# A change to a kernel

A Trainium2 kernel in raw Bass. Each change is traced through the code before it is run; then its result is given, and at the end why.

## The inputs

From the reference program:

~~~python
kernel_name = 'mk_hybrid_d2_jaxref_r8_33ad2d'
~~~

The reference program's inputs, by name, type and shape:

~~~text
L0_attn_a_x: float32 [4, 512, 256]
L0_attn_a_Wqkv: float32 [768, 256]
L0_attn_a_b_qkv: float32 [768]
L0_attn_a_Wout: float32 [256, 256]
L0_attn_a_b_out: float32 [256]
L0_ffn_W_q: float32 [256, 128]
L0_ffn_keys: float32 [2, 64, 64]
L0_ffn_down_embed: float32 [512, 256]
L0_ffn_up_embed: float32 [512, 256]
L0_ffn_gate_w: float32 [256, 1024]
L0_ffn_up_w: float32 [256, 1024]
L0_ffn_down_w: float32 [1024, 256]
L1_attn_a_W_q: float32 [256, 256]
L1_attn_a_W_k: float32 [256, 64]
L1_attn_a_W_v: float32 [256, 64]
L1_attn_a_W_o: float32 [256, 256]
L1_attn_b_W_act: float32 [256, 512]
L1_attn_b_W_val: float32 [256, 256]
L1_attn_b_W_rec: float32 [256, 512]
L1_ffn_w_gate: float32 [256, 1024]
L1_ffn_w_up: float32 [256, 1024]
L1_ffn_w_down: float32 [1024, 256]
~~~

## The kernel

This version passes the check below. Parts that the changes do not touch are left out, as marked.

~~~python
from contextlib import ExitStack
import concourse.bass as bass
import numpy as np
from concourse import mybir
F32 = mybir.dt.float32
F32R = mybir.dt.float32r
BF16 = mybir.dt.bfloat16
I32 = mybir.dt.int32
U32 = mybir.dt.uint32
ALU = mybir.AluOpType
ACT = mybir.ActivationFunctionType
AX = mybir.AxisListType.X
P = 128
B = 4
T = 512
NT = T // P
D = 256
DC = D // P
HEADS = 16
HD = D // HEADS
EPS = 1e-5
INTER = 1024
FC = INTER // P
EXPERTS = 512
EC = EXPERTS // P
NKEYS = 64
TOPK = 8
LOWKEYS = EXPERTS // NKEYS
BIG = 1e30
RSQRT_SEED = float(0x5F3759DF)
class Chain:
    def __init__(self, eng, sem, per):
        self.eng, self.sem, self.per = eng, sem, per
    def start(self, rnd):
        self.base, self.n = rnd * self.per, 0
    def resume(self, rnd):
        self.base = rnd * self.per
    def do(self, ins):
        self.n += 1
        return ins.then_inc(self.sem, 1)
    def sync(self):
        self.eng.wait_ge(self.sem, self.base + self.n)
    def hold(self):
        self.sync()
        self.eng.sem_inc(self.sem, 1)
        self.n += 1
    def step(self, ins):
        self.do(ins)
        self.sync()
    def end(self):
        assert self.n == self.per, (self.n, self.per)
class Scope:
    def __init__(self, nc, name, stack, pool=None):
        self.nc, self.name, self.stack, self.pool = nc, name, stack, pool
    def sb(self, name, shape, dt=F32):
        return self.stack.enter_context(self.nc.sbuf_tensor(f"{self.name}_{name}", shape, dt))
    def sem(self, name):
        if self.pool is None:
            return self.stack.enter_context(self.nc.semaphore(f"{self.name}_{name}"))
        self.pool.append(self.nc.alloc_semaphore(name=f"{self.name}_{name}"))
        return self.pool[-1]
class NormBuffers:
    STEPS = 2 * NT + 1 + 3 + 9
    @staticmethod
    def steps(tiles):
        return 2 * tiles + 1 + 3 + 9
    def __init__(self, s, tiles=NT):
        self.tiles = tiles
        self.stats = s.sb("stats", [P, tiles, 6])
        self.mv = s.sb("mv", [P, tiles, 2])
        self.var = s.sb("var", [P, tiles])
        self.half = s.sb("half", [P, tiles], I32)
# ... lines 73 to 85 left out
    for _ in range(3):
# ... lines 87 to 89 left out
def norm_apply(dve, x, b, nb, xn, first=0):
    for t in range(NT):
        last = dve.tensor_scalar(xn[:, t, :], x[:, 4 * b + t, :], nb.mv[:, first + t, 0:1], nb.y[:, first + t:first + t + 1],
                                 ALU.subtract, ALU.mult)
    return last
def transpose_row(pe, ps, bank, xn, ident):
    for c in range(DC):
        for t in range(NT):
            last = pe.transpose(ps[:, bank + c, t * P:(t + 1) * P], xn[:, t, c * P:(c + 1) * P], ident[:, :])
    return last
class Halves:
    def __init__(self, high, low):
        self.high, self.low = high, low
def products(a, b):
    return [(a.high, b.high), (a.high, b.low), (a.low, b.high)]
def normalise_rows(nc, name, g, xT, cut, queries=None, cut_first=(), load_later=()):
    x, ps, ident = g["x"], g["ps"], g["ident"]
    with ExitStack() as stack:
        s = Scope(nc, name, stack, g["to_clear"])
        nb = NormBuffers(s, B * NT)
        xn = s.sb("xn", [P, 2, NT, D])
        dve_steps = s.sem("dve_steps")
        xn_ready, transposed, xh_ready, xl_ready = s.sem("xn_ready"), s.sem("transposed"), s.sem("xh_ready"), s.sem("xl_ready")
        high_ready, cut_done = s.sem("high_ready"), s.sem("cut_done")
        first_in, all_in = s.sem("first_in"), s.sem("all_in")
        whole = {id(w): s.sb(f"w{k}", w.shape) for k, (w, _) in enumerate([*cut_first, *cut])}
        if queries:
            wq, kb, scores = queries
            qT = s.sb("qT", [P, T])
            q_ready, qt_ready, r_ready, r_free = s.sem("q_ready"), s.sem("qt_ready"), s.sem("r_ready"), s.sem("r_free")
        block = stack.enter_context(nc.Block())
        if cut or cut_first:
            @block.sync
            def _(sp):
                for w, _ in cut_first:
                    sp.dma_start(whole[id(w)][:], w).then_inc(first_in, 16)
                for w, _ in cut:
                    sp.dma_start(whole[id(w)][:], w).then_inc(all_in, 16)
                for dst, src, sem in load_later:
                    sp.dma_start(dst, src).then_inc(sem, 16)
        if cut:
            @block.gpsimd
            def _(pool):
                for k, (w, parts) in enumerate(cut):
                    if k % 2 == 1:
                        pool.wait_ge(high_ready, len(cut_first) + k + 1)
                        pool.tensor_tensor(parts.low[:], whole[id(w)][:], parts.high[:], ALU.subtract).then_inc(cut_done, 1)
# ... lines 137 to 146 left out
            def take(b):
                dve.wait_ge(xh_ready, b + 1)
                dve.tensor_tensor(xT.low[:, :, b, :], ps[:, 4 * (b % 2):4 * (b % 2) + DC, :], xT.high[:, :, b, :], ALU.subtract).then_inc(xl_ready, 1)
# ... lines 150 to 200 left out
            def high_row(b):
                act.wait_ge(transposed, b + 1)
                act.activation(xT.high[:, :, b, :], ps[:, 4 * (b % 2):4 * (b % 2) + DC, :], ACT.Copy).then_inc(xh_ready, 1)
            def copy_scores(b):
                act.wait_ge(q_ready, b + 1)
                act.activation(qT[:, :], ps[:, 2, :], ACT.Copy).then_inc(qt_ready, 1)
                act.wait_ge(r_ready, b + 1)
                act.activation(scores[:, bass.ds(4 * b, NT), :], ps[:, 3, :].rearrange("p (t k) -> p t k", t=NT),
                               ACT.Copy).then_inc(r_free, 1)
# ... lines 210 to 220 left out
def sparse_feed_forward(nc, name, g, w_gate, w_up, w_down, cut, out=None):
    x, ps = g["x"], g["ps"]
    with ExitStack() as outer:
        so = Scope(nc, name, outer)
        xT = Halves(so.sb("xh", [P, DC, B, T], F32R), so.sb("xl", [P, DC, B, T], F32R))
        normalise_rows(nc, name + "n", g, xT, cut)
        stack = outer.enter_context(ExitStack())
        s = Scope(nc, name + "m", stack)
        sg = s.sb("silu", [P, 2, T])
# ... lines 230 to 236 left out
        silu_done, prod_done, mag_done = s.sem("silu_done"), s.sem("prod_done"), s.sem("mag_done")
        sel_done, high_done, low_done = s.sem("sel_done"), s.sem("high_done"), s.sem("low_done")
        down_done, x_done = s.sem("down_done"), s.sem("x_done")
        sel_steps = s.sem("sel_steps")
        stored, sp_waits = s.sem("stored"), s.sem("sp_waits")
        block = stack.enter_context(nc.Block())
        if out is not None:
            @block.sync
            def _(sp):
                with sp.Fori(0, B) as b:
                    sp.wait_ge(x_done, b + 3)
                    sp.sem_inc(sp_waits, 1)
                    sp.dma_start(out[:, bass.ds(4 * b, NT), :], x[:, bass.ds(4 * b, NT), :]).then_inc(stored, 16)
                sp.wait_ge(stored, 16 * B)
        @block.tensor
        def _(pe):
            pe.sem_inc(down_done, 2)
            def gate_up(b, half):
                for r in range(4):
# ... lines 256 to 258 left out
                    pe.wait_ge(silu_done, n + 1)
# ... lines 260 to 264 left out
                    pe.wait_ge(prod_done, n + 1)
# ... lines 266 to 270 left out
            def down(b, half):
                m = 2 * b + half
                if half == 0:
                    pe.wait_ge(x_done, b + 1)
                for r in range(4):
                    j = 4 * half + r
                    pe.wait_ge(low_done, 4 * m + r + 9)
# ... lines 278 to 282 left out
                last.then_inc(down_done, 1)
# ... lines 284 to 293 left out
        def _(act):
            act.sem_inc(silu_done, 2)
            def high_parts(m, half):
                act.wait_ge(sel_done, m + 3)
                act.wait_ge(down_done, m + 1)
                for r in range(4):
                    act.activation(kept.high[:, 4 * half + r, :], h[:, 4 * half + r, :], ACT.Copy).then_inc(high_done, 1)
            def half_chunks(b, half):
                m = 2 * b + half
                for r in range(4):
                    n = 4 * m + r
                    act.wait_ge(gate_ready, n + 1)
                    act.wait_ge(prod_done, n + 1)
                    act.activation(sg[:, r % 2, :], ps[:, 2 * (r % 2), :], ACT.Silu).then_inc(silu_done, 1)
                    act.wait_ge(prod_done, n + 3)
# ... lines 309 to 321 left out
        def _(pool):
            pool.sem_inc(low_done, 8)
            with pool.Fori(0, B) as b:
                for j in range(FC):
                    pool.wait_ge(high_done, FC * b + j + 1)
                    pool.tensor_tensor(kept.low[:, j, :], h[:, j, :], kept.high[:, j, :], ALU.subtract).then_inc(low_done, 1)
        @block.vector
        def _(dve):
            dve.sem_inc(prod_done, 2)
            dve.sem_inc(sel_done, 2)
            dve.sem_inc(x_done, 2)
            c = Chain(dve, sel_steps, 18)
            def product(b, half, r):
                m = 2 * b + half
                n = 4 * m + r
                dve.wait_ge(silu_done, n + 3)
                dve.wait_ge(up_ready, n + 1)
                dve.wait_ge(low_done, n + 1)
                dve.tensor_tensor(h[:, 4 * half + r, :], sg[:, r % 2, :], ps[:, 2 * (r % 2) + 1, :],
                                  ALU.mult).then_inc(prod_done, 1)
            def select(b, half, part):
# ... lines 343 to 358 left out
                if part == 2:
# ... lines 360 to 364 left out
                    dve.sem_inc(sel_done, 1)
            def add_to_x(b):
                dve.wait_ge(down_done, 2 * b + 4)
                for k in range(2):
                    xk = x[:, bass.ds(4 * b + 2 * k, 2), :]
                    last = dve.tensor_tensor(xk, xk, ps[:, 4 + 2 * (b % 2) + k, :].rearrange("p (t d) -> p t d", t=2), ALU.add)
                last.then_inc(x_done, 1)
# ... lines 372 to 384 left out
            half_chunks(B - 1, 1, (B - 1, 0))
            select(B - 1, 1, 0)
            select(B - 1, 1, 1)
# ... lines 388 to 449 stand in the diff
                            last = pe.matmul(ps[:, bank + 1, :], wp[:, c, f0:f0 + P], xp[:, c, b, :],
                                             start=c == 0 and k == 0, stop=c == DC - 1 and k == 2)
                else:
                    wt = wts[:, :, :, :].rearrange("p u i j -> p u (i j)")
                    for u in range(U):
                        last = pe.transpose(ps[:, bank + 1, u * P:(u + 1) * P], wt[:, u, (j - FC) * P:(j - FC + 1) * P],
# ... lines 456 to 526 stand in the diff
                else:
                    ins = dve.tensor_tensor(h[:, j % RING, :].rearrange("f (s p r) -> f s r p", s=2, r=2),
                                            sg[:, j % 2, :].rearrange("f (s p r) -> f s r p", s=2, r=2),
                                            ps[:, 2 * (j % 2) + 1, :].rearrange("f (s r p) -> f s r p", s=2, r=2),
                                            ALU.mult)
                    ins.then_inc(prod_done, 1)
            def wide(ap, shape, axis):
                return ap.unsqueeze(axis).broadcast_to(shape)
# ... lines 535 to 542 stand in the diff
                        c.do(dve.max(ty[:, u, :], sy[:, u, :]))
                    c.sync()
                    c.do(dve.tensor_tensor(pair[:, :, :, :], wide(tx[:, :, :], [P, U, K8, K8], 3),
                                           wide(ty[:, :, :], [P, U, K8, K8], 2), ALU.add))
# ... lines 547 to 554 left out
                if part == 2:
# ... lines 556 to 562 left out
                    c.sync()
                    dve.sem_inc(arg_ready, 1)
                if part == 3:
                    c.do(dve.tensor_tensor(pick[:, :, :, :], rest[:, :, :, :], pair[:, :, :, :], ALU.is_lt))
                    c.do(dve.tensor_copy(ixf[:, :, :], ix[:, :, :]))
                    c.do(dve.tensor_copy(iyf[:, :, :], iy[:, :, :]))
                    c.sync()
                    c.do(dve.reduce_sum(picks[:, :, :], pick[:, :, :, :], AX))
                    c.do(dve.tensor_tensor(hot_x[:, :, :, :], wide(ixf[:, :, :], [P, U, LOWKEYS, K8], 2),
                                           iota[:, 0:LOWKEYS].unsqueeze(1).unsqueeze(3).broadcast_to([P, U, LOWKEYS, K8]),
                                           ALU.is_equal))
                    c.do(dve.tensor_tensor(hot_y[:, :, :, :], wide(iyf[:, :, :], [P, U, NKEYS, K8], 2),
                                           iota[:, :].unsqueeze(1).unsqueeze(3).broadcast_to([P, U, NKEYS, K8]),
                                           ALU.is_equal))
                    c.sync()
                if part == 4:
                    c.do(dve.tensor_tensor(hot_y[:, :, :, :].rearrange("p u j b -> p (u j) b"),
                                           hot_y[:, :, :, :].rearrange("p u j b -> p (u j) b"),
                                           rankw[:, :].unsqueeze(1).broadcast_to([P, U * NKEYS, K8]), ALU.mult))
                    c.do(dve.tensor_tensor(hot_x[:, :, :, :], hot_x[:, :, :, :], wide(picks[:, :, :], [P, U, LOWKEYS, K8], 2),
                                           ALU.mult))
                    c.sync()
                    c.do(dve.reduce_sum(rank[:, :, :], hot_y[:, :, :, :], AX))
                    c.do(dve.reduce_sum(need[:, :, :], hot_x[:, :, :, :], AX))
                    c.sync()
                if part == 5:
                    dve.wait_ge(exp_done, b + 1)
                    c.step(dve.tensor_tensor(rest[:, :, :, :].rearrange("p u a b -> p u (a b)"), ex[:, :, PR],
                                             pick[:, :, :, :].rearrange("p u a b -> p u (a b)"), ALU.mult))
                    c.step(dve.reduce_sum(mass[:, :, :], rest[:, :, :, :], AX))
                    c.step(dve.reduce_sum(zsum[:, :], mass[:, :, :], AX))
# ... lines 594 to 604 left out
                if part == 7:
                    c.step(dve.scalar_tensor_tensor(wts[:, :, :, :], dense[:, :, :, :], K8 + 0.5, wts[:, :, :, :],
                                                    ALU.is_gt, ALU.mult))
                    lastw = wts[:, :, LOWKEYS - 1, NKEYS - 1]
# ... lines 609 to 643 stand in the diff
        self.turns, self.in_bank = {}, {}
    def add(self, job, bank, engine):
        self.number[job] = len(self.number) + 1
        self.bank[job] = bank
        self.turns[engine] = self.turns.get(engine, 0) + 1
        self.freed_by[job], self.count[job] = engine, self.turns[engine]
        self.before[job] = self.in_bank.get(bank)
        self.in_bank[bank] = job
def attention(nc, name, g, w, causal, load_first=(), load_rest=(), load_later=()):
    x, ps, ident, identb = g["x"], g["ps"], g["ident"], g["identb"]
    KH = HEADS if causal else 4
    KT = KH // 2
# ... lines 656 to 660 left out
    STEPS = UNITS * NT
    LAG, PVLAG = 7, 1
    RING = PVLAG + 2
    SC, CTX, MISC = 4, 6, 7
    CHUNKS = ["q0", "k0", "q1", "k1"] if causal else ["q0", "k0", "q1"]
    NCH = len(CHUNKS)
# ... lines 667 to 670 left out
    early, at = [], [([], []) for _ in range(STEPS + LAG + PVLAG + 7)]
    def projections(b):
        for k, ch in enumerate(CHUNKS):
            parts = ["plain"] if causal else ["plain", "swapped"]
# ... lines 675 to 718 left out
    for both in at:
        for half in both:
# ... lines 721 to 723 left out
    with ExitStack() as stack:
        s = Scope(nc, name, stack, g["to_clear"])
        nb0, nb = NormBuffers(Scope(nc, name + "_first", stack), NT), NormBuffers(s, (B - 1) * NT)
        minus = s.sb("minus", [P, (B - 1) * NT])
        xn = s.sb("xn", [P, NT, D])
        xT = Halves(s.sb("xh", [P, DC, T], F32R), s.sb("xl", [P, DC, T], F32R))
        names = ["wq", "wk", "wv"] if causal else ["wq", "wq2", "wk", "wk2", "wv"]
        cut = {n: Halves(s.sb(n + "_high", w[n].shape, F32R), s.sb(n + "_low", w[n].shape, F32R)) for n in names}
        part = Halves(s.sb("part_high", [P, NCH, T], F32R), s.sb("part_low", [P, NCH, T], F32R))
        qs, ks = s.sb("qs", [P, 2, HEADS // 2, T], F32R), s.sb("ks", [P, 2, KT, T], F32R)
# ... lines 734 to 746 left out
        norm0_steps, norm_steps, den_steps = s.sem("norm0_steps"), s.sem("norm_steps"), s.sem("den_steps")
        stats_ready, xn_ready, w_high, w_low = s.sem("stats_ready"), s.sem("xn_ready"), s.sem("w_high"), s.sem("w_low")
        filled, const_ready, const_loaded = s.sem("filled"), s.sem("const_ready"), s.sem("const_loaded")
        ready, free = s.sem("ready"), {"dve": s.sem("free_dve"), "act": s.sem("free_act")}
        xh_ready, high_ready, low_ready = s.sem("xh_ready"), s.sem("high_ready"), s.sem("low_ready")
# ... lines 752 to 755 left out
        ctx_out, x_done, biased = s.sem("ctx_out"), s.sem("x_done"), s.sem("biased")
        x0_in, first_in, rest_in = s.sem("x0_in"), s.sem("first_in"), s.sem("rest_in")
        block = stack.enter_context(nc.Block())
        loads = [16 * 6 * sum(ch[1] == str(half) for ch in CHUNKS) for half in range(2)]
# ... lines 760 to 762 left out
        def wait_weights(eng, sem, n):
            if causal:
                eng.wait_ge(sem, n)
            else:
                eng.wait_ge(g["arrived"]["att1"], g["loads"]["att1"])
# ... lines 768 to 846 left out
            def rows(b, c):
                bank = take_bank(("rows", b, c))
                pe.wait_ge(xn_ready, b + 1)
                for t in range(NT):
                    last = pe.transpose(bank[:, t * P:(t + 1) * P], xn[:, t, c * P:(c + 1) * P], ident[:, :])
                last.then_inc(ready, 1)
# ... lines 853 to 1005 left out
            def rows(b, c):
                act.wait_ge(ready, jobs.number[("rows", b, c)])
                if b > 0 and c == 0:
                    job = ("values", b - 1, VJ - 1)
                    act.wait_ge(ready, jobs.number[job])
                act.activation(xT.high[:, c, :], ps[:, jobs.bank[("rows", b, c)], :], ACT.Copy).then_inc(xh_ready, 1)
# ... lines 1012 to 1109 left out
            def normalise(b):
                pool.wait_ge(stats_ready, 1)
                pool.wait_ge(ready, jobs.number[("rows", b - 1, DC - 1)])
                for t in range(NT):
                    c = NT * (b - 1) + t
                    last = pool.tensor_scalar(xn[:, t, :], x[:, 4 * b + t, :], minus[:, c:c + 1], nb.y[:, c:c + 1],
                                              ALU.add, ALU.mult)
                last.then_inc(xn_ready, 1)
# ... lines 1118 to 1146 left out
            def rows(b, c):
                job = ("rows", b, c)
                dve.wait_ge(xh_ready, DC * b + c + 1)
                dve.tensor_tensor(xT.low[:, c, :], ps[:, jobs.bank[job], :], xT.high[:, c, :], ALU.subtract).then_inc(free["dve"], 1)
# ... lines 1151 to 1245 left out
    x, ps, ident = g["x"], g["ps"], g["ident"]
    with ExitStack() as stack:
        s = Scope(nc, name, stack, g["to_clear"])
        nb = NormBuffers(s)
        xn = s.sb("xn", [P, NT, D])
        xT = s.sb("xT", [P, DC, T])
# ... lines 1252 to 1255 left out
        norm_steps, soft_steps = s.sem("norm_steps"), s.sem("soft_steps")
        xn_ready, e_ready, tr_ready, xt_ready = s.sem("xn_ready"), s.sem("e_ready"), s.sem("tr_ready"), s.sem("xt_ready")
        max_ready, exp_done, att_ready, at_ready = s.sem("max_ready"), s.sem("exp_done"), s.sem("att_ready"), s.sem("at_ready")
        attt_ready, out_ready, x_done = s.sem("attt_ready"), s.sem("out_ready"), s.sem("x_done")
        block = stack.enter_context(nc.Block())
# ... lines 1261 to 1315 left out
            def normalise(b):
                cn.start(b)
                norm_stats(dve, cn, g, b, nb)
                cn.end()
            def add_to_x(b):
                dve.wait_ge(out_ready, b + 1)
                xb = x[:, bass.ds(4 * b, NT), :]
                dve.tensor_tensor(xb, xb, ps[:, 4:6, :].rearrange("p k (t d) -> p (k t) d", t=2), ALU.add).then_inc(x_done, 1)
# ... lines 1324 to 1347 left out
def gated_scan(nc, name, g, w_act, w_val, w_rec, key):
    x, ps, ident = g["x"], g["ps"], g["ident"]
    with ExitStack() as outer:
        so = Scope(nc, name, outer)
# ... lines 1352 to 1354 left out
        with ExitStack() as stack:
            s = Scope(nc, name + "g", stack)
            nb = NormBuffers(s)
            xn = s.sb("xn", [P, NT, D])
            xT = s.sb("xT", [P, DC, T + 1])
# ... lines 1360 to 1363 left out
            norm_steps, z_steps = s.sem("norm_steps"), s.sem("z_steps")
            zero_done = s.sem("zero_done")
            xn_ready, transposed, xt_ready = s.sem("xn_ready"), s.sem("transposed"), s.sem("xt_ready")
# ... lines 1367 to 1420 left out
            def _(dve):
# ... lines 1422 to 1424 left out
                def normalise(b):
                    cn.start(b)
                    norm_stats(dve, cn, g, b, nb)
                    cn.end()
                def gates(b):
# ... lines 1430 to 1442 left out
                    dve.tensor_tensor(zz[:, :, b, :], z[:, :, :], rpeak[:, :].unsqueeze(1).broadcast_to([P, 2, T]),
                                      ALU.mult).then_inc(z_done, 1)
                    dve.wait_ge(z_done, b + 2)
                normalise(0)
                norm_apply(dve, x, 0, nb, xn).then_inc(xn_ready, 1)
                with dve.Fori(1, B) as b:
                    normalise(b)
                    dve.wait_ge(transposed, b)
                    norm_apply(dve, x, b, nb, xn).then_inc(xn_ready, 1)
                    gates(b - 1)
                gates(B - 1)
        with ExitStack() as stack:
# ... lines 1455 to 1459 left out
            taken, prefix_done, kv_ready, out_ready, x_done = s.sem("taken"), s.sem("prefix_done"), s.sem("kv_ready"), s.sem("out_ready"), s.sem("x_done")
# ... lines 1461 to 1465 left out
            def _(dve):
# ... lines 1467 to 1496 left out
                dve.sem_inc(taken, 2)
                cr = Chain(dve, row_steps, 6)
                co = Chain(dve, out_steps, 1)
                def finish(b):
# ... lines 1501 to 1505 left out
                    dve.sem_inc(prefix_done, 1)
                def add_to_x(b, r):
                    dve.wait_ge(out_ready, b + 1 + 2)
                    co.start(b)
                    co.step(dve.tensor_tensor(prod[:, :], ps[:, 2 * r:2 * r + 2, :].rearrange("p b n -> p (b n)"), r4[:, b, :], ALU.mult))
                    dve.sem_inc(taken, 1)
                    xb = x[:, bass.ds(4 * b, NT), :]
                    dve.tensor_tensor(xb, xb, prod[:, :].rearrange("p (t d) -> p t d", t=NT), ALU.add).then_inc(x_done, 1)
                    dve.wait_ge(x_done, b + 1)
# ... lines 1515 to 1523 left out
            def _(act):
                act.sem_inc(out_ready, 2)
                with act.Fori(0, B // 2) as i:
                    for r in range(2):
                        b = 2 * i + r
                        act.wait_ge(prefix_done, b + 1)
                        act.wait_ge(out_ready, b + 1)
                        act.activation(kv[:, r, :, :], zz[:, :, b, :], ACT.Copy).then_inc(kv_ready, 1)
            @block.tensor
            def _(pe):
# ... lines 1534 to 1543 left out
def stages(nc, a, out):
    with ExitStack() as stack:
        def place(names, into):
            return {n: into.enter_context(nc.sbuf_tensor("sb_" + n, list(a[n].shape), a[n].dtype)) for n in names}
        x = stack.enter_context(nc.sbuf_tensor("x", [P, B * NT, D], F32))
        ps = stack.enter_context(nc.psum_tensor("ps", [P, 8, T], F32))
        common = ["ident", "identb", "iota", "rankw"]
        att0 = ["a0_wq", "a0_wk", "a0_bqk", "a0_wv", "a0_bv", "a0_bias", "a0_mask_qk", "a0_mask_kq", "a0_wo", "a0_bo"]
        ffn0 = ["f0_gate", "f0_up", "f0_down", "f0_de", "f0_ue"]
        att1 = ["a1_wq", "a1_wq2", "a1_wk", "a1_wk2", "a1_wv", "a1_wo", "a1_cosq", "a1_sinq", "a1_cosk", "a1_sink"]
        ffn1 = ["f1_gate", "f1_up", "f1_down"]
        scan = ["s_act", "s_rec", "s_val"]
        sb, loads = {}, {}
        sb.update(place([*common, "f0_kb"], stack))
        def place_halves(names, into):
            return {n: Halves(*(into.enter_context(nc.sbuf_tensor(f"{n}_{part}", list(a[n].shape), F32R))
                                for part in ("high", "low"))) for n in names}
        def clear_semaphores():
            nc.clear_and_free_semaphores(g["to_clear"])
# ... lines 1563 to 1565 left out
        arrived = {key: stack.enter_context(nc.semaphore("arrived_" + key)) for key in ("router", "att1", "scan")}
        def loading(names, key):
            loads[key] = 16 * len(names)
            return [(sb[n][:], a[n], arrived[key]) for n in names]
        g = dict(x=x, to_clear=[], ps=ps, arrived=arrived, loads=loads, ident=sb["ident"], identb=sb["identb"],
                 iota=sb["iota"], rankw=sb["rankw"])
        with ExitStack() as first:
# ... lines 1573 to 1575 left out
            attention(nc, "attn0", g, w_of("a0_", att0), True,
                      [(x[:, 0:NT, :], a["x"][:, 0:NT, :]), *[(sb[n][:], a[n]) for n in first_names]],
                      [*[(sb[n][:], a[n]) for n in rest_names], (x[:, NT:, :], a["x"][:, NT:, :])],
                      loading(["iota", "rankw", "f0_kb"], "router"))
        sb.update(place(att1, stack))
# ... lines 1581 to 1590 stand in the diff
        with nc.Block() as block:
            @block.sync
            def _(sp):
                for dst, src, sem in loading(scan, "scan"):
                    sp.dma_start(dst, src).then_inc(sem, 16)
        attention(nc, "attn1", g, w_of("a1_", att1), False)
        halves = place_halves(ffn1, stack)
# ... lines 1598 to 1600 left out
def bf16_bits(v):
    bits = v.astype(np.float32).view(np.uint32)
    bits = (bits + 0x7FFF + ((bits >> 16) & 1)) & np.uint32(0xFFFF0000)
    return (bits >> 16).astype(np.uint16)
# ... lines 1605 to 1608 left out
def shape_constants():
# ... lines 1610 to 1615 left out
    for which, heads in (("q", HEADS // 2), ("k", 4)):
        d = head_rows(heads) % HD
        sign = np.where(d % 2 == 0, -1.0, 1.0)
        turn["a1_cos" + which] = np.cos(angles).T[d // 2].astype(np.float32)
        turn["a1_sin" + which] = (np.sin(angles).T[d // 2] * sign[:, None]).astype(np.float32)
    return {
# ... lines 1622 to 1629 stand in the diff
    return np.ascontiguousarray(w.reshape(w.shape[0] // P, P, w.shape[1]).transpose(1, 0, 2))
def swapped(w):
    return w.reshape(w.shape[0], -1, 2)[:, :, ::-1].reshape(w.shape)
def laid_out(v):
    half = INTER // 2
    member = np.array([4 * (P * hf + p) + r for hf in range(2) for r in range(4) for p in range(P)])
    paired = np.array([2 * p + part for part in range(2) for p in range(P)])
    kb = np.zeros((P, B, P), np.float32)
# ... lines 1638 to 1644 left out
    return {
        "x": np.ascontiguousarray(v["L0_attn_a_x"].reshape(B * NT, P, D).transpose(1, 0, 2)),
        "a0_wq": rows(wqkv[:, 0:D][:, order]), "a0_wk": rows(wqkv[:, D:2 * D][:, order]), "a0_wv": rows(wqkv[:, 2 * D:]),
        "a0_bqk": np.ascontiguousarray(np.stack([bq[:P], bk[:P], bq[P:], bk[P:]], 1)), "a0_bv": np.tile(bqkv[2 * D:], (P, 1)),
        "a0_wo": rows(v["L0_attn_a_Wout"].T), "a0_bo": np.tile(v["L0_attn_a_b_out"], (P, 1)),
# ... lines 1650 to 1675 left out
~~~

## The check

Each version is built for the chip and then run in the instruction-level simulator with its race detector on. The run must end, and the outputs must be finite and agree with the reference within bounds. A version can fail by a data race, a semaphore race, a deadlock, NaN or inf, wrong values, a read of memory that it has not written, or a refusal by the build. The simulator fills memory that was never written with NaN and refuses most reads of bytes that still belong to an earlier tile. The race detector takes semaphore waits and drains, with what follows from them, as order. Queue order serves between TensorE's matmuls and transposes, except in the row-tile case below; on another engine it does not order a compute instruction's write after an earlier compute instruction's read, whatever the distance. It also counts as data races, when nothing orders them, two engines on one PSUM bank and 32-partition quadrant, reads included; two matmuls from different row tiles of one tiling mode into one bank and quadrant; and two Pool instructions in which different Q7 cores both read or both write the same 16 partitions, the cores being counted from each operand's start partition. A wait on an engine's compute instruction covers its earlier compute instructions. Most reads of SBUF or PSUM bytes last written under another tensor's name are refused, padding included.

## Change 1, to the kernel above

~~~diff
--- before.py
+++ after.py
@@ -388,62 +388,138 @@
             add_to_x(B - 2)
             select(B - 1, 1, 2)
             add_to_x(B - 1)
-def expert_feed_forward(nc, name, g, w, cut, cut_first, load_later=()):
-    w_gate, w_up, w_down, w_de, w_ue = (w[n] for n in ("gate", "up", "down", "de", "ue"))
+def at_least(eng, sem, n):
+    if n > 0:
+        eng.wait_ge(sem, n)
+def tile_stats(dve, c, x, tiles, nb):
+    for k, t in enumerate(tiles):
+        c.do(dve.bn_stats(nb.stats[:, k, :], x[:, t, :]))
+    c.hold()
+    for k in range(len(tiles)):
+        c.do(dve.bn_aggr(nb.mv[:, k, :], nb.stats[:, k, :]))
+    c.sync()
+    c.step(dve.tensor_scalar(nb.var[:, :], nb.mv[:, :, 1], EPS, None, ALU.add))
+    c.step(dve.tensor_scalar(nb.half[:, :], nb.var[:, :].bitcast(I32), 1, None, ALU.logical_shift_right))
+    c.step(dve.tensor_scalar(nb.y[:, :].bitcast(I32), nb.half[:, :], -1.0, RSQRT_SEED, ALU.mult, ALU.add))
+    for _ in range(3):
+        c.step(dve.tensor_tensor(nb.t[:, :], nb.y[:, :], nb.y[:, :], ALU.mult))
+        c.step(dve.scalar_tensor_tensor(nb.t[:, :], nb.t[:, :], -0.5, nb.var[:, :], ALU.mult, ALU.mult))
+        c.step(dve.scalar_tensor_tensor(nb.y[:, :], nb.t[:, :], 1.5, nb.y[:, :], ALU.add, ALU.mult))
+    c.end()
+def expert_feed_forward(nc, name, g, w, sources=None, load_later=()):
+    w_gate, w_up, w_down, w_de, w_ue, wq, kb = (w[n] for n in ("gate", "up", "down", "de", "ue", "wq", "kb"))
     x, ps, ident = g["x"], g["ps"], g["ident"]
-    with ExitStack() as outer:
-        so = Scope(nc, name, outer)
-        xT = Halves(so.sb("xh", [P, DC, B, T], F32R), so.sb("xl", [P, DC, B, T], F32R))
-        scores = so.sb("scores", [P, B * NT, P])
-        normalise_rows(nc, name + "n", g, xT, cut, (w["wq"], w["kb"], scores), cut_first, load_later)
-        stack = outer.enter_context(ExitStack())
-        s = Scope(nc, name + "m", stack, g["to_clear"])
-        NCH = FC + EC
-        U = NT
-        K8 = TOPK
+    ROWS = [0, 2, 1, 3]
+    ROW_BANK = [4, 6, 6, 4]
+    NCH = FC + EC
+    U = NT
+    K8 = TOPK
+    RING, LAG = 4, 3
+    CHUNKS = B * NCH
+    with ExitStack() as stack:
+        s = Scope(nc, name, stack, g["to_clear"])
+        xT = Halves(s.sb("xh", [P, DC, B, T], F32R), s.sb("xl", [P, DC, B, T], F32R))
+        scores = s.sb("scores", [P, B * NT, P])
+        nb = [NormBuffers(Scope(nc, f"{name}_norm{i}", stack), 2 * NT) for i in range(2)]
+        minus = s.sb("minus", [P, 2 * NT])
+        xn = s.sb("xn", [P, 2, NT, D])
         sg = s.sb("silu", [P, 2, T])
-        RING, LAG = 4, 3
+        q_row = s.sb("qT", [P, T])
+        qT = [q_row, sg[:, 1, :], q_row, q_row]
         h = s.sb("h", [P, RING, T])
         hc = Halves(s.sb("h_high", [P, RING, T], F32R), s.sb("h_low", [P, RING, T], F32R))
         sx, sy = s.sb("sx", [P, U, NKEYS]), s.sb("sy", [P, U, NKEYS])
         tx, ty, ts = s.sb("tx", [P, U, K8]), s.sb("ty", [P, U, K8]), s.sb("ts", [P, U, K8])
         ix, iy = s.sb("ix", [P, U, K8], U32), s.sb("iy", [P, U, K8], U32)
-        ixf, iyf = s.sb("ixf", [P, U, K8]), s.sb("iyf", [P, U, K8])
+        ixf, iyf = s.sb("ixf", [P, U, K8], BF16), s.sb("iyf", [P, U, K8], BF16)
         pair, rest = s.sb("pair", [P, U, K8, K8]), s.sb("rest", [P, U, K8, K8])
         pick = s.sb("pick", [P, U, K8, K8])
         arg = s.sb("arg", [P, U, LOWKEYS + NKEYS + K8 * K8])
         ex = s.sb("ex", [P, U, LOWKEYS + NKEYS + K8 * K8])
-        picks, mass = s.sb("picks", [P, U, K8]), s.sb("mass", [P, U, K8])
+        picks, mass = s.sb("picks", [P, U, K8], BF16), s.sb("mass", [P, U, K8])
         zsum, rz, hi = s.sb("zsum", [P, U]), s.sb("rz", [P, U]), s.sb("hi", [P, U])
-        hot_x = s.sb("hot_x", [P, U, LOWKEYS, K8])
-        need = s.sb("need", [P, U, LOWKEYS])
-        hot_y = s.sb("hot_y", [P, U, NKEYS, K8])
-        rank = s.sb("rank", [P, U, NKEYS])
-        dense, wts = s.sb("dense", [P, U, LOWKEYS, NKEYS]), s.sb("wts", [P, U, LOWKEYS, NKEYS])
+        hot_x = s.sb("hot_x", [P, U, LOWKEYS, K8], BF16)
+        need = s.sb("need", [P, U, LOWKEYS], BF16)
+        hot_y = s.sb("hot_y", [P, U, NKEYS, K8], BF16)
+        rank = s.sb("rank", [P, U, NKEYS], BF16)
+        dense, wts = s.sb("dense", [P, U, LOWKEYS, NKEYS], BF16), s.sb("wts", [P, U, LOWKEYS, NKEYS])
         iota, rankw = g["iota"], g["rankw"]
         gate_ready, up_ready = s.sem("gate_ready"), s.sem("up_ready")
         silu_done, prod_done = s.sem("silu_done"), s.sem("prod_done")
         high_done, low_done = s.sem("high_done"), s.sem("low_done")
         down_done, x_done = s.sem("down_done"), s.sem("x_done")
         arg_ready, exp_done, w_ready = s.sem("arg_ready"), s.sem("exp_done"), s.sem("w_ready")
-        route_steps = s.sem("route_steps")
-        block = stack.enter_context(nc.Block())
+        route_steps, norm_steps, stats_ready = s.sem("route_steps"), s.sem("norm_steps"), s.sem("stats_ready")
+        xn_ready, transposed, xh_ready, xl_ready = s.sem("xn_ready"), s.sem("transposed"), s.sem("xh_ready"), s.sem("xl_ready")
+        q_ready, qt_ready, r_ready, r_free = s.sem("q_ready"), s.sem("qt_ready"), s.sem("r_ready"), s.sem("r_free")
         LO, HI = slice(0, LOWKEYS), slice(LOWKEYS, LOWKEYS + NKEYS)
         PR = slice(LOWKEYS + NKEYS, LOWKEYS + NKEYS + K8 * K8)
+        H = INTER // 2
+        parts = [] if sources is None else [
+            ("wq", wq, (slice(None), slice(None), slice(None))),
+            ("gate", w_gate, (slice(None), slice(None), slice(0, H))), ("up", w_up, (slice(None), slice(None), slice(0, H))),
+            ("down", w_down, (slice(None), slice(0, FC // 2), slice(None))),
+            ("gate", w_gate, (slice(None), slice(None), slice(H, INTER))), ("up", w_up, (slice(None), slice(None), slice(H, INTER))),
+            ("down", w_down, (slice(None), slice(FC // 2, FC), slice(None))),
+            ("de", w_de, (slice(None), slice(None), slice(None))), ("ue", w_ue, (slice(None), slice(None), slice(None)))]
+        CUTS_BEFORE_ROWS, CUTS_BEFORE_CHUNKS = 3, 6
+        part_in = [s.sem(f"part{k}_in") for k in range(len(parts))]
+        w_high, w_low = s.sem("w_high"), s.sem("w_low")
+        block = stack.enter_context(nc.Block())
+        @block.sync
+        def _(sp):
+            for k, (key, halves, at) in enumerate(parts):
+                sp.dma_start(halves.low[at].bitcast(F32), sources[key][at]).then_inc(part_in[k], 16)
+            for dst, src, sem in load_later:
+                sp.dma_start(dst, src).then_inc(sem, 16)
         @block.tensor
         def _(pe):
-            pe.sem_inc(down_done, RING)
+            def weights(key, after=False):
+                found = [k for k, part in enumerate(parts) if part[0] == key]
+                if found:
+                    pe.wait_ge(w_low, found[-1 if after else 0] + 1)
+            def rows(k):
+                pe.wait_ge(xn_ready, k + 1)
+                if k == 2:
+                    pe.wait_ge(r_free, 2)
+                if k == 3:
+                    pe.wait_ge(x_done, 1)
+                transpose_row(pe, ps, ROW_BANK[k], xn[:, k % 2, :, :], ident).then_inc(transposed, 1)
+            def queries(k):
+                weights("wq")
+                pe.wait_ge(xl_ready, k + 1)
+                for c in range(DC):
+                    for i, (wp, xp) in enumerate(products(wq, xT)):
+                        last = pe.matmul(ps[:, ROW_BANK[k], :], wp[:, c, :], xp[:, c, ROWS[k], :], start=c == 0 and i == 0,
+                                         stop=c == DC - 1 and i == 2)
+                last.then_inc(q_ready, 1)
+            def router(k):
+                pe.wait_ge(g["arrived"]["router"], g["loads"]["router"])
+                pe.wait_ge(qt_ready, k + 1)
+                for t in range(NT):
+                    last = pe.matmul(ps[:, ROW_BANK[k] + 1, t * P:(t + 1) * P], qT[k][:, t * P:(t + 1) * P], kb[:, ROWS[k], :],
+                                     start=True, stop=True)
+                last.then_inc(r_ready, 1)
             def chunk(b, j):
                 n = NCH * b + j
                 bank = 2 * (j % 2)
-                pe.wait_ge(silu_done, n + 1)
+                if j == 0:
+                    pe.wait_ge(xl_ready, ROWS.index(b) + 1)
+                if b == 0 and j in (0, FC // 2):
+                    weights("gate", j > 0)
+                    weights("up", j > 0)
+                if b == 0 and j == FC:
+                    weights("de")
+                if j == FC:
+                    pe.wait_ge(w_ready, b + 1)
+                at_least(pe, silu_done, n - 1)
                 gate, f0 = (w_gate, j * P) if j < FC else (w_de, (j - FC) * P)
                 for c in range(DC):
                     for k, (wp, xp) in enumerate(products(gate, xT)):
                         last = pe.matmul(ps[:, bank, :], wp[:, c, f0:f0 + P], xp[:, c, b, :],
                                          start=c == 0 and k == 0, stop=c == DC - 1 and k == 2)
                 last.then_inc(gate_ready, 1)
-                pe.wait_ge(prod_done, n + 1)
+                at_least(pe, prod_done, n - 1)
                 if j < FC:
                     for c in range(DC):
                         for k, (wp, xp) in enumerate(products(w_up, xT)):
@@ -456,71 +532,125 @@
                                             ident[:, :])
                 last.then_inc(up_ready, 1)
             def down(b, j):
+                bank = 4 + 2 * (b % 2)
                 if j == 0:
-                    pe.wait_ge(x_done, b + 1)
-                pe.wait_ge(low_done, NCH * b + j + 1 + RING)
+                    pe.wait_ge(r_free, [2, 3, 4, 4][b])
+                    at_least(pe, x_done, b - 1)
+                if b == 0 and j in (0, FC // 2):
+                    weights("down", j > 0)
+                if b == 0 and j == FC:
+                    weights("ue")
+                pe.wait_ge(low_done, NCH * b + j + 1)
                 down_w, jw = (w_down, j) if j < FC else (w_ue, j - FC)
                 for t in range(NT):
                     for k, (hp, wp) in enumerate(products(hc, down_w)):
-                        last = pe.matmul(ps[:, 4 + t // 2, (t % 2) * D:(t % 2 + 1) * D], hp[:, j % RING, t * P:(t + 1) * P],
+                        last = pe.matmul(ps[:, bank + t // 2, (t % 2) * D:(t % 2 + 1) * D], hp[:, j % RING, t * P:(t + 1) * P],
                                          wp[:, jw, :], start=j == 0 and t % 2 == 0 and k == 0,
                                          stop=j == NCH - 1 and k == 2, skip_group_check=True)
                 last.then_inc(down_done, 1)
-            def batch_row(b, before):
+            for step in (rows, queries, router):
+                for k in range(2):
+                    step(k)
+            for b in range(B):
                 for j in range(NCH):
-                    if j == FC:
-                        pe.wait_ge(w_ready, b + 1)
                     chunk(b, j)
                     if j >= LAG:
                         down(b, j - LAG)
-                    elif before is not None:
-                        down(before, NCH - LAG + j)
-            batch_row(0, None)
-            with pe.Fori(1, B) as b:
-                batch_row(b, b - 1)
+                    elif b > 0:
+                        down(b - 1, NCH - LAG + j)
+                    if b < 2 and j == 5:
+                        rows(2 + b)
+                    if b < 2 and j == 6:
+                        queries(2 + b)
+                    if b < 2 and j == 7:
+                        router(2 + b)
             for j in range(NCH - LAG, NCH):
                 down(B - 1, j)
         @block.scalar
         def _(act):
-            act.sem_inc(silu_done, 2)
-            def high_part(b, j):
-                n = NCH * b + j
-                act.wait_ge(prod_done, n + 3)
-                act.wait_ge(down_done, n + 1)
-                act.activation(hc.high[:, j % RING, :], h[:, j % RING, :], ACT.Copy).then_inc(high_done, 1)
-            def batch_row(b, exp_at):
+            def cut(k):
+                if k < len(parts):
+                    key, halves, at = parts[k]
+                    act.wait_ge(part_in[k], 16)
+                    act.activation(halves.high[at], halves.low[at].bitcast(F32), ACT.Copy).then_inc(w_high, 1)
+            def high_row(k):
+                act.wait_ge(transposed, k + 1)
+                act.activation(xT.high[:, :, ROWS[k], :], ps[:, ROW_BANK[k]:ROW_BANK[k] + DC, :], ACT.Copy).then_inc(xh_ready, 1)
+            def copy_queries(k):
+                act.wait_ge(q_ready, k + 1)
+                act.activation(qT[k][:, :], ps[:, ROW_BANK[k], :], ACT.Copy).then_inc(qt_ready, 1)
+            def copy_scores(k):
+                act.wait_ge(r_ready, k + 1)
+                act.activation(scores[:, NT * ROWS[k]:NT * ROWS[k] + NT, :],
+                               ps[:, ROW_BANK[k] + 1, :].rearrange("p (t k) -> p t k", t=NT), ACT.Copy).then_inc(r_free, 1)
+            def high_part(n):
+                act.wait_ge(prod_done, n + 1)
+                at_least(act, down_done, n - RING + 1)
+                act.activation(hc.high[:, n % RING, :], h[:, n % RING, :], ACT.Copy).then_inc(high_done, 1)
+            for k in range(CUTS_BEFORE_ROWS):
+                cut(k)
+            for k in range(2):
+                high_row(k)
+            for k in range(CUTS_BEFORE_ROWS, CUTS_BEFORE_CHUNKS):
+                cut(k)
+            for k in range(2):
+                copy_queries(k)
+            for k in range(2):
+                copy_scores(k)
+            for b in range(B):
                 for j in range(NCH):
                     n = NCH * b + j
                     act.wait_ge(gate_ready, n + 1)
-                    act.wait_ge(prod_done, n + 1)
+                    at_least(act, prod_done, n - 1)
                     act.activation(sg[:, j % 2, :], ps[:, 2 * (j % 2), :], ACT.Silu).then_inc(silu_done, 1)
-                    if j >= 1:
-                        high_part(b, j - 1)
-                    if j == exp_at:
+                    if n >= 1:
+                        high_part(n - 1)
+                    if j == (4 if b == 0 else 0):
                         act.wait_ge(arg_ready, b + 1)
                         act.activation(ex[:, :, :], arg[:, :, :], ACT.Exp).then_inc(exp_done, 1)
-                high_part(b, NCH - 1)
-            batch_row(0, 4)
-            with act.Fori(1, B) as b:
-                batch_row(b, 0)
+                    if b == 0 and j < 3:
+                        cut(CUTS_BEFORE_CHUNKS + j)
+                    if b < 2 and j == 6:
+                        high_row(2 + b)
+                    if b < 2 and j == 7:
+                        copy_queries(2 + b)
+                    if b < 2 and j == 8:
+                        copy_scores(2 + b)
+            high_part(CHUNKS - 1)
         @block.gpsimd
         def _(pool):
-            pool.sem_inc(low_done, RING)
-            with pool.Fori(0, B) as b:
+            def normalise(k):
+                i = k // 2
+                for t in range(NT):
+                    c = NT * (k % 2) + t
+                    last = pool.tensor_scalar(xn[:, k % 2, t, :], x[:, NT * ROWS[k] + t, :], minus[:, c:c + 1], nb[i].y[:, c:c + 1],
+                                              ALU.add, ALU.mult)
+                last.then_inc(xn_ready, 1)
+            for k, (key, halves, at) in enumerate(parts):
+                pool.wait_ge(w_high, k + 1)
+                pool.tensor_tensor(halves.low[at], halves.low[at].bitcast(F32), halves.high[at], ALU.subtract).then_inc(w_low, 1)
+            for b in range(B):
                 for j in range(NCH):
-                    pool.wait_ge(high_done, NCH * b + j + 1)
+                    n = NCH * b + j
+                    pool.wait_ge(high_done, n + 1)
                     pool.tensor_tensor(hc.low[:, j % RING, :], h[:, j % RING, :], hc.high[:, j % RING, :],
                                        ALU.subtract).then_inc(low_done, 1)
+                    if b < 2 and j == 1:
+                        pool.wait_ge(stats_ready, 1)
+                        pool.wait_ge(transposed, 1 + b)
+                        normalise(2 + b)
         @block.vector
         def _(dve):
-            dve.sem_inc(prod_done, 2)
-            dve.sem_inc(x_done, 1)
             c = Chain(dve, route_steps, 54)
+            def take(k):
+                dve.wait_ge(xh_ready, k + 1)
+                dve.tensor_tensor(xT.low[:, :, ROWS[k], :], ps[:, ROW_BANK[k]:ROW_BANK[k] + DC, :], xT.high[:, :, ROWS[k], :],
+                                  ALU.subtract).then_inc(xl_ready, 1)
             def product(b, j):
                 n = NCH * b + j
-                dve.wait_ge(silu_done, n + 3)
+                dve.wait_ge(silu_done, n + 1)
                 dve.wait_ge(up_ready, n + 1)
-                dve.wait_ge(low_done, n + 1)
+                at_least(dve, low_done, n - RING + 1)
                 if j < FC:
                     dve.tensor_tensor(h[:, j % RING, :], sg[:, j % 2, :], ps[:, 2 * (j % 2) + 1, :],
                                       ALU.mult).then_inc(prod_done, 1)
@@ -535,8 +665,8 @@
             def route(b, part):
                 if part == 0:
                     c.start(b)
-                    c.do(dve.tensor_copy(sx[:, :, :], scores[:, bass.ds(2 * b, 2), :].rearrange("p s (r k) -> p s r k", r=2)))
-                    c.do(dve.tensor_copy(sy[:, :, :], scores[:, bass.ds(2 * b + 2 * NT, 2), :].rearrange("p s (r k) -> p s r k", r=2)))
+                    c.do(dve.tensor_copy(sx[:, :, :], scores[:, 2 * b:2 * b + 2, :].rearrange("p s (r k) -> p s r k", r=2)))
+                    c.do(dve.tensor_copy(sy[:, :, :], scores[:, 2 * b + 2 * NT:2 * b + 2 * NT + 2, :].rearrange("p s (r k) -> p s r k", r=2)))
                     c.hold()
                     for u in range(U):
                         c.do(dve.max(tx[:, u, :], sx[:, u, :]))
@@ -609,35 +739,41 @@
                     dve.tensor_tensor(lastw, lastw, hi[:, :], ALU.add).then_inc(w_ready, 1)
                     c.end()
             def add_to_x(b):
-                dve.wait_ge(down_done, NCH * (b + 1) + RING)
+                dve.wait_ge(down_done, NCH * (b + 1))
                 for k in range(2):
-                    xk = x[:, bass.ds(4 * b + 2 * k, 2), :]
-                    last = dve.tensor_tensor(xk, xk, ps[:, 4 + k, :].rearrange("p (t d) -> p t d", t=2), ALU.add)
+                    xk = x[:, 4 * b + 2 * k:4 * b + 2 * k + 2, :]
+                    last = dve.tensor_tensor(xk, xk, ps[:, 4 + 2 * (b % 2) + k, :].rearrange("p (t d) -> p t d", t=2), ALU.add)
                 last.then_inc(x_done, 1)
-            def batch_row(b, before, following):
-                if before is not None:
+            cn = Chain(dve, norm_steps, NormBuffers.steps(2 * NT))
+            for i in range(2):
+                cn.start(i)
+                tile_stats(dve, cn, x, [NT * ROWS[2 * i + k] + t for k in range(2) for t in range(NT)], nb[i])
+                if i == 0:
+                    for k in range(2):
+                        norm_apply(dve, x, ROWS[k], nb[0], xn[:, k, :, :], NT * k).then_inc(xn_ready, 1)
+                    for k in range(2):
+                        take(k)
+                else:
+                    dve.tensor_scalar(minus[:, :], nb[1].mv[:, :, 0], -1.0, None, ALU.mult).then_inc(stats_ready, 1)
+            for b in range(B):
+                if b > 0:
                     c.resume(b)
                 for j in range(NCH):
                     product(b, j)
-                    if before is not None and j == LAG - 1:
-                        add_to_x(before)
-                    if before is None and j < FC:
-                        route(b, j)
-                    if before is not None and j < FC - EC:
+                    if b > 0 and j == LAG:
+                        add_to_x(b - 1)
+                    if b == 0 and j < FC:
+                        route(0, j)
+                    if b > 0 and j < FC - EC:
                         route(b, EC + j)
-                    if following is not None and j >= FC:
-                        route(following, j - FC)
-            batch_row(0, None, 1)
-            with dve.Fori(1, B - 1) as b:
-                batch_row(b, b - 1, b + 1)
-            batch_row(B - 1, B - 2, None)
+                    if b < 2 and j == 6:
+                        take(2 + b)
+                    if b + 1 < B and j >= FC:
+                        route(b + 1, j - FC)
             add_to_x(B - 1)
 SLOT = 32
 UNIT = 4
 DATA = 48
-def at_least(eng, sem, n):
-    if n > 0:
-        eng.wait_ge(sem, n)
 class Jobs:
     def __init__(self):
         self.number, self.bank, self.freed_by, self.count, self.before = {}, {}, {}, {}, {}
@@ -1581,10 +1717,9 @@
         early = stack.enter_context(ExitStack())
         halves = place_halves(["f0_wq", *ffn0], early)
         experts = dict({n[3:]: w for n, w in halves.items()}, kb=sb["f0_kb"])
-        expert_feed_forward(nc, "moe0", g, experts, cut=[(a[n], halves[n]) for n in ffn0],
-                            cut_first=[(a["f0_wq"], halves["f0_wq"])], load_later=loading(att1, "att1"))
+        expert_feed_forward(nc, "moe0", g, experts, {n[3:]: a[n] for n in halves}, loading(att1, "att1"))
         feature_attention(nc, "feat", g)
-        expert_feed_forward(nc, "moe1", g, experts, cut=[], cut_first=[])
+        expert_feed_forward(nc, "moe1", g, experts)
         early.close()
         clear_semaphores()
         sb.update(place(scan, stack))
@@ -1622,8 +1757,8 @@
         "ident": np.eye(P, dtype=np.float32), "identb": in_halves(np.eye(P, dtype=np.float32)),
         "a0_mask_qk": in_halves(mask), "a0_mask_kq": in_halves(mask.T),
         "a0_bias": np.float32(HD ** 0.5) * bias[np.array([2 * i + e for e in range(2) for i in range(HEADS // 2)])],
-        "iota": np.tile(np.arange(NKEYS, dtype=np.float32), (P, 1)),
-        "rankw": np.tile(TOPK - np.arange(TOPK, dtype=np.float32), (P, 1)),
+        "iota": bf16_bits(np.tile(np.arange(NKEYS, dtype=np.float32), (P, 1))),
+        "rankw": bf16_bits(np.tile(TOPK - np.arange(TOPK, dtype=np.float32), (P, 1))),
         **turn,
     }
 def rows(w):
~~~

### Trace

**Step 1. The hunks in order.**
- Hunk 1 moves `at_least` up and adds `tile_stats`. It fuses `normalise_rows` into `expert_feed_forward`, with `ROWS=[0,2,1,3]` and `ROW_BANK=[4,6,6,4]`, and adds `minus`, `xn`, `q_row` and an alias of `sg[:,1,:]`. Nine weight parts arrive in the `low` halves. Several router buffers become BF16. The preset of `down_done` goes, and in hunk 2 those of `silu_done`, `prod_done`, `low_done` and `x_done`.
- Hunk 2 puts `down` on bank `4+2*(b%2)`, unrolls the rows, slots `rows/queries/router` and `high_row/copy_queries/copy_scores` into rows 0 and 1, and adds Pool `normalise` and DVE `take`.
- Hunk 3 makes the indices of `scores` static in `route` part 0.
- Hunk 4 rewrites `add_to_x` and the DVE loop.
- Hunk 5 changes the calls. Hunk 6 makes `iota` and `rankw` bf16.

**Step 2. Ring counts without presets.** NCH = 12, which is divisible by 2 and by RING = 4, so j%2 = n%2 and j%4 = n%4.
- Chunk n=0 waits on neither `silu_done` nor `prod_done`. n=2 waits `silu_done` 1 and `prod_done` 1, so chunk 0 has left banks 0 and 1. n=47 waits 46, which is chunk 45.
- `product` n=4 waits `low_done` 1, and n=47 waits 44, which is chunk 43 in the same slot.
- `high_part(4)` waits `down_done` 1. Pool's write of `hc.low` inherits that through `high_done`.

These equal the old waits minus their presets.

**Step 3. Weights.** The DMA of part k fills `halves.low[at].bitcast(F32)`. ACT waits `part_in[k]` 16 and writes `high`; Pool waits `w_high` k+1 and rewrites `low` in place. PE waits `w_low`: wq 1; gate 2 and up 3; down 4; second halves 5, 6, 7; de 8; ue 9. ACT performs cuts 6, 7, 8 after silu 0, 1, 2, while Pool waits for all nine before its first low part. `down(0,0)` is issued after chunk 3 and waits `low_done` 1. ACT needs only chunks 0 to 2 to reach the last cut, and those need `w_low` 3, so there is no cycle. In moe1 `parts` is empty and all these waits vanish, with the weights already cut.

**Step 4. Banks 4 to 7.**
- k=0 uses 4,5 and k=1 uses 6,7. `queries` waits `xl_ready` k+1, by which time ACT and DVE have both read the transposes.
- k=2 at b=0, j=5 takes 6,7 after `r_free` 2, while `down(0)` holds 4,5.
- `down(1,0)` waits `r_free` 3.
- k=3 at b=1, j=5 takes 4,5 after `x_done` 1, so `add_to_x(0)` has read them.
- `down(2,0)` waits `r_free` 4 and `x_done` 1; `down(3,0)` waits `x_done` 2.

The reads and writes on each bank are separated by these waits.

**Step 5. The alias and `xn`.** `qT[1]` is `sg[:,1,:]`. Silu of n=1 overwrites it after `gate_ready` 2, and PE issued that gate matmul after `router(1)`; matmuls complete in program order. `q_row` is reused at k=2 after `q_ready` 3, which follows `router(0)`. Pool's `normalise(2)` rewrites slot 0 after `transposed` 1, and `normalise(3)` rewrites slot 1 after `transposed` 2. Both read `minus` and `nb[1].y` behind `stats_ready`.

**Step 6. Legality and space.** `reduce_sum` now writes BF16 into `picks`, `need` and `rank`. The sums are small integers (at most 8 for counts and single ranks), exact in bf16. Whether a low-precision allowance surrounds these calls is in no printed line. For space, the main phase gains about 10 KiB (`xn`, `q_row`) plus 0.8 KiB of norm buffers, and loses 4 KiB in `hot_y`, 4 KiB in `dense` and about 1 KiB in `hot_x` and `rank`. The growth is near 1.5 KiB. The `att1` shapes are left out, so no total can be formed.

**Step 7. Who orders `scores` before `route`?** `copy_scores(k)` writes tiles `4*ROWS[k]` to `4*ROWS[k]+3`: k=0 gives 0–3, k=1 gives 8–11, k=2 gives 4–7, k=3 gives 12–15. `route(b,0)` reads `2b:2b+2` and `2b+8:2b+10`.
- `route(0,0)` reads 0,1 and 8,9. DVE has just issued `product(0,0)`, which waited `silu_done` 1. ACT's silu 0 follows `copy_scores(1)`, so both copies are covered.
- `route(1,0)` at b=0, j=8 reads 2,3 and 10,11, covered the same way.
- `route(2,0)` at b=1, j=8 reads 4,5 and 12,13. Tiles 4,5 come from k=2, in row 0. Tiles 12,13 come from `copy_scores(3)`, which ACT issues at b=1 under `if b < 2 and j == 8`.

**Step 8. Does anything order `copy_scores(3)` before that read?** ACT's order at b=1, j=8 is silu n=20 (`silu_done` becomes 21), `high_part(19)`, then `copy_scores(3)`. DVE's order is `product(1,8)`, with waits `silu_done` 21, `up_ready` 21 and `low_done` 17, then `route(2,0)`. The first wait covers ACT only up to silu 20, which comes before the copy. `up_ready` 21 comes from PE; PE's latest ACT knowledge there is `qt_ready` 4 from `router(3)` at j=7, plus `silu_done` 19. `low_done` 17 carries `high_done` 17. The only waits for `r_free` 4 are in `down(2,0)` and `down(3,0)` on PE, in later rows. Part 0 itself is `c.start(b)` followed directly by the two copies. In the old code the whole `normalise_rows` block finished before this one began; that separation went with the fusion.

So ACT's write of tiles 12,13 and DVE's `tensor_copy(sy...)` are unordered, in moe0 and again in moe1. If DVE arrives first in moe0, it would also read unwritten bytes of `scores`. After `silu_done` 21 DVE has one product and the `sx` copy ahead of it, and ACT has `high_part(19)` ahead of its copy, so either may come first.

**Step 9. Remaining places.** `route(3,0)` at b=2, j=8 reads 6,7 and 14,15, and is covered by silu n=32. `add_to_x(b-1)` at j=LAG waits `down_done` 12b; PE issues the last of those downs after chunk 2 of row b, ahead of chunk 3. Chain counts stay at 54, with `resume` restoring the base.

**Step 10. Weighing.** Rings, banks, weight cuts and aliases close. The missing order between `copy_scores(3)` and `route(2,0)` exists on every schedule. An unwritten read depends on timing, and a builder refusal over the BF16 sums rests on nothing printed. The forecast is a data race on `scores`.

Verdict before the run: it fails with a data race (chance of passing: 5 in 100).

### Result

The version was refused by the build.

~~~text
ValueError: Not accumulating in float32! This might be a precision bug. Fix or silence `with nc.allow_low_precision(reason=...):`
  line 1720, in stages: expert_feed_forward(nc, "moe0", g, experts, {n[3:]: a[n] for n in halves}, loading(att1, "att1"))
  line 642, in expert_feed_forward: @block.vector
  line 766, in _: route(0, j)
  line 700, in route: c.do(dve.reduce_sum(picks[:, :, :], pick[:, :, :, :], AX))
~~~

## Trying a fix

The message stops at line 700, `dve.reduce_sum(picks...)`, reached from `route(0, j)` at line 766 in the moe0 call of line 1720: a `reduce_sum` must not write to a type narrower than float32 outside `nc.allow_low_precision`. Step 6 left that open. The change made `picks` BF16 at its `s.sb` line, and gave `need` and `rank` the same type; their sums in part 4 would be refused next. Exact small integers do not matter to this check. The three outputs have to be float32 again; silencing would step round the check, and a cast afterwards would break the 54-step chain. `hot_x`, `hot_y` and `dense` can stay BF16. The race of step 8 also stands: DVE needs `r_free` 4 before `route(2, 0)` reads tiles 12 and 13.

~~~diff
--- before.py
+++ after.py
@@ -437,10 +437,10 @@
         arg = s.sb("arg", [P, U, LOWKEYS + NKEYS + K8 * K8])
         ex = s.sb("ex", [P, U, LOWKEYS + NKEYS + K8 * K8])
-        picks, mass = s.sb("picks", [P, U, K8], BF16), s.sb("mass", [P, U, K8])
+        picks, mass = s.sb("picks", [P, U, K8]), s.sb("mass", [P, U, K8])
         zsum, rz, hi = s.sb("zsum", [P, U]), s.sb("rz", [P, U]), s.sb("hi", [P, U])
         hot_x = s.sb("hot_x", [P, U, LOWKEYS, K8], BF16)
-        need = s.sb("need", [P, U, LOWKEYS], BF16)
+        need = s.sb("need", [P, U, LOWKEYS])
         hot_y = s.sb("hot_y", [P, U, NKEYS, K8], BF16)
-        rank = s.sb("rank", [P, U, NKEYS], BF16)
+        rank = s.sb("rank", [P, U, NKEYS])
         dense, wts = s.sb("dense", [P, U, LOWKEYS, NKEYS], BF16), s.sb("wts", [P, U, LOWKEYS, NKEYS])
         iota, rankw = g["iota"], g["rankw"]
@@ -666,4 +666,5 @@
                 if part == 0:
                     c.start(b)
+                    dve.wait_ge(r_free, 2 + 2 * (b // 2))
                     c.do(dve.tensor_copy(sx[:, :, :], scores[:, 2 * b:2 * b + 2, :].rearrange("p s (r k) -> p s r k", r=2)))
                     c.do(dve.tensor_copy(sy[:, :, :], scores[:, 2 * b + 2 * NT:2 * b + 2 * NT + 2, :].rearrange("p s (r k) -> p s r k", r=2)))
~~~

All three sums now write float32, and the wait asks for 2, 2, 4 and 4 score copies, so `scores` is ordered. ACT reaches `copy_scores(3)` with `product(1, 7)` done, and `router(3)` needs nothing later from DVE, so no cycle appears. The chain stays at 54. The three buffers grow by 640 bytes per partition, a small risk of space; mixed BF16 and float32 operands and left-out lines carry the rest. Chance of passing: 77 in 100.

The patched version was refused by the build.

~~~text
DOES NOT COMPILE: [INTERNAL_ERROR] [NCC_INLA001] Unhandled exception with message: === BIR verification failed ===
Reason: Instruction output is consumed by FP32r matmult I-4559 but is not rounded to FP32r
Instruction: I-4516
Opcode: DMACopy
Instruction Source: (DMACopy: I-4516)Source Kernel "kernel:"File "kernel.py",line 472
Output index: 0
Argument AP:
Access Pattern: [[256,128],[1,256]]
Offset: 0
Memory Location: {f0_wq_low}@SB<0,53024>(128x1024)#Internal DebugInfo: <f0_wq_low||[128, 2, 128]>
[cut]
~~~

### A second try, on top of the first

The float32 refusal is gone; another fault, which it hid, now shows. The back end's message names DMACopy I-4516 into `f0_wq_low`, 128 rows of 256 elements, and the FP32r matmul I-4559 that takes that memory. The change's `sp.dma_start(halves.low[at].bitcast(F32), ...)` puts unrounded weights there. Pool rewrites them before PE reads, but the refusal still counts the DMA as a writer. All nine parts share the form. Raw weights need a buffer that no FP32r matmul reads. Separate ones would take 33 KiB. `wts` holds two 4 KiB slots, and its first router write likely lies in left-out part 6, after `product(0, 4)` waited `low_done` 1, hence after all nine cuts. A reused slot needs a wait for `w_low` k-1.

~~~diff
--- before.py
+++ after.py
@@ -464,4 +464,11 @@
             ("de", w_de, (slice(None), slice(None), slice(None))), ("ue", w_ue, (slice(None), slice(None), slice(None)))]
         CUTS_BEFORE_ROWS, CUTS_BEFORE_CHUNKS = 3, 6
+        stage = wts[:, :, :, :].rearrange("p u i j -> p (u i j)")
+        SLOT_SIZE = U * LOWKEYS * NKEYS // 2
+        def raw(k):
+            _, halves, at = parts[k]
+            shape = halves.low[at].shape
+            start = SLOT_SIZE * (k % 2)
+            return stage[:, start:start + shape[1] * shape[2]].rearrange("p (a n) -> p a n", a=shape[1])
         part_in = [s.sem(f"part{k}_in") for k in range(len(parts))]
         w_high, w_low = s.sem("w_high"), s.sem("w_low")
@@ -470,5 +477,6 @@
         def _(sp):
             for k, (key, halves, at) in enumerate(parts):
-                sp.dma_start(halves.low[at].bitcast(F32), sources[key][at]).then_inc(part_in[k], 16)
+                at_least(sp, w_low, k - 1)
+                sp.dma_start(raw(k), sources[key][at]).then_inc(part_in[k], 16)
             for dst, src, sem in load_later:
                 sp.dma_start(dst, src).then_inc(sem, 16)
@@ -573,5 +581,5 @@
                     key, halves, at = parts[k]
                     act.wait_ge(part_in[k], 16)
-                    act.activation(halves.high[at], halves.low[at].bitcast(F32), ACT.Copy).then_inc(w_high, 1)
+                    act.activation(halves.high[at], raw(k), ACT.Copy).then_inc(w_high, 1)
             def high_row(k):
                 act.wait_ge(transposed, k + 1)
@@ -629,5 +637,5 @@
             for k, (key, halves, at) in enumerate(parts):
                 pool.wait_ge(w_high, k + 1)
-                pool.tensor_tensor(halves.low[at], halves.low[at].bitcast(F32), halves.high[at], ALU.subtract).then_inc(w_low, 1)
+                pool.tensor_tensor(halves.low[at], raw(k), halves.high[at], ALU.subtract).then_inc(w_low, 1)
             for b in range(B):
                 for j in range(NCH):
~~~

The `low` halves are now written only by Pool's subtraction into F32R, and `high` only by ACT, the form the passing kernel used. The largest part is 1024 floats, one slot of `wts`, so no memory is added. SP waits only for cuts two parts back, and those need no later DMA, so no cycle arises. Risks: a left-out early write of `wts`, the bf16 constants, and further refusals behind this one. Chance of passing: 77 in 100.

The patched version passed the check.

The runs confirm both refusals gone and the outputs within bounds in the simulator; the patched version was not run on a chip. It cures the faults. The `r_free` wait was not tested alone. Only `route(2, 0)` lacked it; in the other three rows it asks for copies that the `silu_done` wait of the preceding product already covers, so there it adds no order. Given up are BF16 in three buffers and loads queued without waits. "have to be float32 again" overstates: the message also offers an allowance. That `wts` is first written late, and the passing kernel's `high` writer, were guesses at left-out lines. The passing kernel's printed Pool loop subtracts only every second part of `cut`, so that Pool alone wrote the `low` halves there is not shown either.

## Why change 1 failed

Two build rules decide the case, both read from the messages. First, a `reduce_sum` may not write a type narrower than float32 unless it stands in an explicit allowance; that the values are small whole numbers does not change the rule. Before the change the three outputs took the default `F32` of `Scope.sb`.

Second, a load from a kernel input whose output an FP32r matmul consumes has to round that output to FP32r. A plain load of raw weights into `halves.low` does not, and the build refused it although Pool overwrites those bytes before PE reads them. Before the change the raw weights landed in the separate `whole` buffers, allocated with `s.sb(f"w{k}", w.shape)` at the default `F32`. There Pool's printed subtraction read every second part of `cut` and wrote `parts.low`; the other subtractions are left out. The printed loads of `cut_first` and `cut` wrote only `whole`, not the halves that the matmuls take. The bitcast to `F32` changes the view of the load, not the memory that the matmul takes.

On a chip. The build refuses this version, so no program exists and nothing reaches a chip.

The trace in hindsight. Step 6 noticed that "`reduce_sum` now writes BF16" and argued from exact sums, which does not answer a dtype check. It left the allowance open because none is printed, yet the printed diff adds none and the earlier float32 outputs needed none. Step 10 then ranked a race above a refusal that comes before any run.

Step 3 followed the order of load, cut and rewrite rightly, but did not ask whether a load may write an operand of an FP32r matmul at all. The second refusal came from there, and step 10's claim that the weight cuts "close" is false for the same reason.

The race of steps 7 and 8 holds on a recount: `route(2,0)` reads tiles 12 and 13 behind `silu_done` 21, while `copy_scores(3)` comes later on ACT, and no DVE wait reaches it. The build stopped first, so the race was never run. The patched version closes it with `dve.wait_ge(r_free, 2 + 2 * (b // 2))`.

To carry over. When a change narrows buffers to BF16, look at each one that is the output of `reduce_sum`: it needs float32 or an explicit allowance, however exact the values are. When raw data is loaded in place into an operand of an FP32r matmul, check every writer of that memory for rounding, not just the last. Rank both refusals above any race.
